# A change to a kernel

A Trainium2 kernel in raw Bass. Each change is traced through the code before it is run; then its result is given, and at the end why.

## The inputs

From the reference program:

~~~python
kernel_name = 'mk_gnn_preln_d4_gnn_r8_c3aec7'
~~~

The reference program's inputs, by name, type and shape:

~~~text
x: float32 [1250, 512]
src: int32 [20000]
dst: int32 [20000]
edge_type_2: int32 [20000]
node_vec1: float32 [1250, 1]
L0_gnn_f_w1: float32 [64, 16]
L0_gnn_f_b1: float32 [16]
L0_gnn_f_w2: float32 [16, 16]
L0_gnn_f_b2: float32 [16]
L0_gnn_s1_w: float32 [4, 16, 512]
L0_gnn_s1_b: float32 [4, 512]
L0_gnn_b1_w: float32 [4, 16, 512]
L0_gnn_b1_b: float32 [4, 512]
L0_gnn_wq: float32 [4, 512, 512]
L0_gnn_bq: float32 [4, 512]
L0_gnn_wk: float32 [4, 512, 512]
L0_gnn_bk: float32 [4, 512]
L0_gnn_wv: float32 [4, 512, 512]
L0_gnn_bv: float32 [4, 512]
L0_gnn_wo: float32 [4, 512, 512]
L0_gnn_bo: float32 [4, 512]
L0_gnn_s2_w: float32 [4, 16, 512]
L0_gnn_s2_b: float32 [4, 512]
L0_gnn_b2_w: float32 [4, 16, 512]
L0_gnn_b2_b: float32 [4, 512]
L0_gnn_m_w1: float32 [4, 512, 512]
L0_gnn_m_b1: float32 [4, 512]
L0_gnn_m_w2: float32 [4, 512, 512]
L0_gnn_m_b2: float32 [4, 512]
L1_gnn_wc: float32 [512, 512]
L1_gnn_wn: float32 [512, 512]
L1_gnn_bias: float32 [512]
L2_gnn_basis1: float32 [30, 512, 512]
L2_gnn_att1: float32 [2, 30]
L2_gnn_gate_w1: float32 [2, 512, 1]
L2_gnn_root1: float32 [512, 512]
L2_gnn_bias1: float32 [512]
L2_gnn_basis2: float32 [30, 512, 512]
L2_gnn_att2: float32 [2, 30]
L2_gnn_gate_w2: float32 [2, 512, 1]
L2_gnn_root2: float32 [512, 512]
L2_gnn_bias2: float32 [512]
L3_gnn_label: int32 [1]
L3_gnn_W1_l: float32 [512, 512]
L3_gnn_W1_r: float32 [512, 512]
L3_gnn_b1: float32 [512]
L3_gnn_W2_l: float32 [512, 512]
L3_gnn_W2_r: float32 [512, 512]
L3_gnn_b2: float32 [512]
~~~

## The kernel

This version passes the check below. Parts that the changes do not touch are left out, as marked.

~~~python
from contextlib import ExitStack
import numpy as np
import concourse.bass as bass
from concourse import mybir
F32, F32R, F16, BF16 = mybir.dt.float32, mybir.dt.float32r, mybir.dt.float16, mybir.dt.bfloat16
I32 = mybir.dt.int32
ALU, ACT, AX = mybir.AluOpType, mybir.ActivationFunctionType, mybir.AxisListType
N, D, E = 1250, 512, 20000
P = 125
T = N // P
KD = D // 128
HEADS, BLOCKS, BASES = 4, 4, 30
DH = D // HEADS
COND, FREQS = 16, 32
EC = E // P
BUCKETS = 2 * T
RUNS = 4
PLACE = T * N + 12
GROUP, STEPS = 512, 4
GROUPS = (E + BUCKETS * (GROUP - 1)) // GROUP
SLOTS = GROUPS * STEPS
QUARTER = 314
HALF = 2 * QUARTER
HALVES = (0, N - HALF)
COLS = ((0, 418), (418, 416), (834, 416))
WIDE = ((0, 512), (512, 512), (1024, 226))
EPS = 1e-5
BIG = 1.0e30
PREP = (10, 20, 30)
COND_AT = (40, 43, 46)
PARTS = {None: range(6), 0: range(0, 1), 1: range(1, 4), 2: range(4, 6), 3: range(2, 6)}
TILES_BEFORE = (4, 7)
POST_BANKS = (4, 5, 2, 6, 7)
EARLY, LATE = 18, 12
class Job:
    def __init__(self, slot, full, reuse, emptied):
        self.slot, self.full, self.reuse, self.emptied = slot, full, reuse, emptied
class Walk:
    def __init__(self):
        self.n = 0
    def take(self):
        n, self.n = self.n, self.n + 1
        return Job(n % 2, n + 1, n // 2 or None, n // 2 + 1)
def at(i, per, k):
    return i * per + k
def plan_block(w):
    g = {"proj": {}, "mrow": {}, "den": {}, "out": {}}
    def project(h, part=None):
        if h < HEADS:
            g["proj"].setdefault(h, []).extend(w.take() for _ in PARTS[part])
    def max_row(h):
        if h < HEADS:
            g["mrow"][h] = [w.take() for _ in range(3)]
# ... lines 54 to 73 left out
LIN_PER_BLOCK = _w.n
class PostWalk:
    def __init__(self):
        self.n = 0
    def take(self):
        n, self.n = self.n, self.n + 1
        k = len(POST_BANKS)
        return Job(n % k, n + 1, n // k or None, n // k + 1)
def plan_post():
    w, g = PostWalk(), {}
    def tiles(*names):
        for name in names:
            g[name] = [w.take() for _ in range(T)]
    def woven(*names):
        for name in names:
            g[name] = []
        for _ in range(T):
            for name in names:
                g[name].append(w.take())
# ... lines 93 to 99 left out
    woven(("mean3", 1), ("self3", 1))
    return g
NORM1, NORM2, TURN2, NORM3, TURN3 = range(5)
POST_NORM = {NORM1: 2 * BLOCKS, NORM2: 2 * BLOCKS + 1, NORM3: 2 * BLOCKS + 2}
MIX = ([(n, (0, 1)) for n in range(80)] + [(n, (0,)) for n in range(80, BASES * KD)]
       + [(n, (1,)) for n in range(80, BASES * KD)])
class Score:
    def __init__(self, n, kind, h, j, before):
        self.n, self.slot, self.kind, self.h, self.j, self.before = n, n % 2, kind, h, j, before
def plan_scores():
    out, last = [], [None, None]
    def add(kind, h, j):
        s = Score(len(out), kind, h, j, last[len(out) % 2])
        last[s.slot] = s
        out.append(s)
    for j in range(2 * T):
        add("max", 0, j)
    for h in range(HEADS):
        for j in range(2 * T):
            add("exp", h, j)
            if h + 1 < HEADS:
                add("max", h + 1, j)
    return out
SCORES = {(s.kind, s.h, s.j): s for s in plan_scores()}
SCORES_PER_BLOCK = len(SCORES)
EXPS = MAXES = HEADS * 2 * T
def build(nc, a, out):
    stack = ExitStack()
    with stack:
        def sem(name):
            return stack.enter_context(nc.semaphore(name))
        def sb_in(ctx):
            return lambda name, shape, dt: ctx.enter_context(nc.sbuf_tensor(name, shape, dt))
        sb = sb_in(stack)
        mixed_d = nc.dram_tensor("mixed_d", (2, D, D), F32, kind="Internal").ap()
        gate_rows_d = nc.dram_tensor("gate_rows_d", (2, 2, D), F32, kind="Internal").ap()
        ct2_d = nc.dram_tensor("ct2_d", (N, N), F16, kind="Internal").ap()
        crow_d = nc.dram_tensor("crow_d", (N, N), F16, kind="Internal").ap()
        x = sb("x", [P, T, D], F32)
        yT = sb("yT", [128, KD, N], F32)
        big = sb("big", [128, T * D], F32)
        vrow = big[0:P, :].rearrange("p (t d) -> p t d", d=D)
        hidT = big[:, 0:KD * N].rearrange("p (k n) -> p k n", n=N)
        w = [sb(f"w{s}", [128, KD, D], F32) for s in range(3)]
        ident = sb("ident", [128, 128], F32)
# ... lines 145 to 158 left out
        ps = stack.enter_context(nc.psum_tensor("ps", [128, 8 * 512], F32))
        def in_banks(p, c0):
            return ps[0:p, c0:c0 + 1024].rearrange("p (b n) -> p b n", n=512)[:, :, 0:QUARTER]
        def in_quarters(rows):
            return rows.rearrange("p (b n) -> p b n", n=QUARTER)
        def lin_ps(job, parts, n, c0=0):
            return ps[0:parts, 3072 + 512 * job.slot + c0:3072 + 512 * job.slot + c0 + n]
        def post_ps(job, parts, n, c0=0):
            b = 512 * POST_BANKS[job.slot] + c0
            return ps[0:parts, b:b + n]
        def score_ps(slot):
            return in_banks(P, slot * 1024)
        o_ps = ps[:, 2048:3072]
        o_halves = in_banks(128, 2048)
        def scale_ps(t):
            return ps[0:P, (t % 2) * 1024:(t % 2) * 1024 + D]
        def turn_ps(t):
            return ps[:, (t % 2) * 1024 + 512:(t % 2) * 1024 + 1024].rearrange("p (k n) -> p k n", k=KD)
# ... lines 177 to 196 left out
        crow_copied = sem("crow_copied")
# ... lines 198 to 223 left out
        score_full = sem("score_full")
        exp_done = sem("exp_done")
        shifted = sem("shifted")
# ... lines 227 to 229 left out
        pv_done = sem("pv_done")
        psum_done = sem("psum_done")
# ... lines 232 to 239 left out
        def turned_counts(s):
            return prob[:].rearrange("p s n -> p (s n)").bitcast(F16)[:, (s % 3) * N:(s % 3 + 1) * N]
# ... lines 242 to 244 left out
        def per_node_rows(dt, half):
            return typed[:, half * (PLACE // 2):(half + 1) * (PLACE // 2)].bitcast(dt)[:, 0:T * N].rearrange("p (t n) -> p t n", n=N)
# ... lines 247 to 308 left out
        sm("qk_hi_end", [P, 5000 - (T - 1) * D], F32)
        lite_ring = sm("lite_ring", [128, 4, D], F32)
        sm("qk_lo_end", [P, 2504 - 4 * D], F32)
        lite_acc = sm("lite_acc", [128, 2, D], F32)[:]
        mlp.close()
        att = ExitStack()
        sl = sb_in(att)
        qk_hi = sl("qk_hi", [128, 2, 2, N], F32R)
        qk_lo = sl("qk_lo", [128, 2, 2, N], F32R)
        prob = sl("prob", [P, 3, HALF], F32)
        pacc = sl("pacc", [P, N], F32)
        oT = sl("oT", [128, N], F32)
        xn = pacc[:, 0:2 * D].rearrange("p (s d) -> p s d", d=D)
        y = prob[:].rearrange("p s n -> p (s n)")[:, 0:2 * D].rearrange("p (s d) -> p s d", d=D)
        skip_x_last = prob[:].rearrange("p s n -> p (s n)")[:, 2 * D:3 * D]
        junk = pacc[:].bitcast(F16)[:, 0:N]
        cw = sl("cw", [128, 4, D], F32R)
        stage = oT[:, 0:2 * D].rearrange("p (a d) -> p a d", d=D)
        shift = sl("shift", [P, N], F32)
        bias_r = sl("bias_r", [P, D], F32R)
        two_rows = sl("two_rows", [P, P], F32R)
        bcol = sl("bcol", [128, 3, KD], F32)
        mxp = sl("mxp", [P, T, 2], F32)
        nmx = sl("nmx", [P, T], F32R)
        mx = sl("mx", [P, T], F32)
        ident_r = sl("ident_r", [P, P + 1], F32R)
        rden = sl("rden", [P, T], F32)
        att.close()
        keep.close()
        post = ExitStack()
        so = sb_in(post)
        so("ct_place", [P, PLACE], F16)
        py = so("py", [P, 2, D], F32)
        pieces = so("pieces", [P, 2, T, D], F32R)
        counts_r = so("counts_r", [P, 2, T, P], F32R)
        ct2 = so("ct2", [P, T, N], F16)
        agg_all = so("agg", [128, T * D], F32)
# ... lines 346 to 390 left out
        def _(sp):
# ... lines 392 to 399 left out
            for layer in range(2):
                for r in range(2):
                    sp.dma_start(gate_rows_d[layer, r, :].rearrange("(k p) -> k p", p=128),
                                 a["gate_w"].rearrange("p (a k r) -> a r k p", a=2, r=2)[layer, r, :, :],
                                 allow_slow_non_contiguous=True).then_inc(gate_rows_out, 16)
            sp.wait_ge(payload_ready, 1)
            sp.dma_start(noise, a["node_vec1"].partition_broadcast(2 * FREQS)).then_inc(phase_ready, 16)
# ... lines 407 to 410 left out
            def load_block(i):
                sp.dma_start(brow[:], a["brow"][i].partition_broadcast(P)).then_inc(blkc_in, 16)
                sp.dma_start(bcol[:].rearrange("p k c -> p (k c)"), a["bcol"][i]).then_inc(blkc_in, 16)
            def load_second_matrices(i):
                sp.wait_ge(cw_ready, at(i, 2, 1))
                sp.dma_start(stage, a["cw2"][i]).then_inc(stage_in, 16)
# ... lines 417 to 425 left out
            for i in range(BLOCKS):
                g = plan_block(walk)
                def load(s, name, j):
                    sp.dma_start(w[s][:], a[name][j].rearrange("(k p) n -> p k n", p=128)).then_inc(w_in[s], 16)
# ... lines 430 to 434 left out
                def basis_chunks(b0, b1):
                    for b in range(b0, b1):
                        u = i * BASES + b
                        if u >= 4:
                            sp.wait_ge(lite_used, u - 3)
                        sp.dma_start(lite_ring[:, u % 4, :], a["basis1"][b, i * 128:(i + 1) * 128, :]).then_inc(lite_in[u % 4], 16)
                sp.wait_ge(score_full, at(i, SCORES_PER_BLOCK, SCORES_PER_BLOCK))
                if i == BLOCKS - 1:
                    sp.wait_ge(pv_done, at(i, EXPS, EXPS))
                    sp.wait_ge(psum_done, at(i, EXPS, EXPS))
                    sp.dma_start(skip_x, a["x"][0:(T - 1) * P, :].rearrange("(t p) d -> p t d", p=P)).then_inc(skip_in, 16)
                    sp.dma_start(skip_x_last, a["x"][(T - 1) * P:T * P, :]).then_inc(skip_in, 16)
# ... lines 447 to 501 left out
        def _(pool):
            def drained_inc(s):
                nc.gpsimd.drain().then_inc(s, 1)
# ... lines 505 to 539 left out
            def stack_matrices(ln, loads):
                pool.wait_ge(stage_in, loads)
                mine = cw[:, 2 * ln:2 * ln + 2, :]
                nc.gpsimd.tensor_tensor(mine, stage, zcol[:].unsqueeze(1).to_broadcast([128, 2, D]), ALU.add)
                nc.gpsimd.drain()
                for rows in (slice(32, 64), slice(96, 128)):
                    nc.gpsimd.tensor_tensor(mine[rows], stage[rows], mine[rows].bitcast(F32), ALU.subtract)
                    nc.gpsimd.drain()
# ... lines 548 to 562 left out
            def tile_powers(k):
                for t in range(T):
                    pool.wait_ge(tile_var, k * T + t + 1)
                    nc.gpsimd.tensor_tensor(rstd[:, t:t + 1], var[:, t:t + 1], mhalf[:, t:t + 1], ALU.pow).then_inc(tile_rstd, 1)
            for i in range(BLOCKS):
                for half in range(2):
# ... lines 569 to 583 left out
                    for h in range(HEADS):
                        for j in range(2 * T):
# ... lines 586 to 588 left out
                            p0 = c0 - HALVES[j // T]
                            pool.wait_ge(prob_ready, at(i, EXPS, n + 1))
                            if j == 0 and h:
                                pool.wait_ge(sums_read, at(i, HEADS, h))
                            if j % T == 0:
                                nc.gpsimd.tensor_tensor(pacc[:, c0:c0 + nn], prob[:, n % 3, p0:p0 + nn],
                                                        zcol[0:P, :].to_broadcast([P, nn]), ALU.add).then_inc(psum_done, 1)
                            else:
                                pool.wait_ge(psum_done, at(i, EXPS, n))
                                nc.gpsimd.tensor_tensor(pacc[:, c0:c0 + nn], pacc[:, c0:c0 + nn], prob[:, n % 3, p0:p0 + nn],
                                                        ALU.add).then_inc(psum_done, 1)
            g = plan_post()
            def late_load(dst_, src_, job, signal):
                pool.wait_ge(post_full, job.full)
                nc.gpsimd.dma_start(dst_, src_).then_inc(signal, 16)
            def matrix(name):
                return a[name].rearrange("(k p) n -> p k n", p=128)
            def count_rows(d):
                return d.rearrange("(t p) n -> p t n", p=P)
# ... lines 608 to 622 left out
        def _(dve):
            V = nc.vector
            def statistics(count):
                V.drain()
                for t in range(T):
                    V.bn_stats(stats[:, t % 2, :], x[:, t, :])
                    V.drain()
                    V.bn_aggr(mv[:, t, :], stats[:, t % 2, :])
                V.drain()
                V.tensor_scalar(var[:], mv[:, :, 1], EPS, None, ALU.add).then_inc(var_ready, 1)
                dve.wait_ge(rstd_ready, count)
                V.scalar_tensor_tensor(out=nmr[:], in0=mv[:, :, 0], scalar=-1.0, in1=rstd[:],
                                       op0=ALU.mult, op1=ALU.mult).then_inc(norm_ready, 1)
# ... lines 636 to 716 left out
            def first_norm():
                dve.wait_ge(pre_in, 80)
                statistics(1)
                dve.wait_ge(phase_ready, 16)
                V.tensor_scalar(turns, noise, freq[:], 1.0 / 16.0, ALU.mult, ALU.mult)
                V.drain()
                V.tensor_scalar(turns, turns, quarter[:], None, ALU.add)
                V.drain()
                V.tensor_scalar(whole, turns, 12582912.0, -12582912.0, ALU.add, ALU.add)
                V.drain()
                V.tensor_tensor(turns, turns, whole, ALU.subtract)
                V.drain().then_inc(emb_ready, 1)
            def finish_silu():
                dve.wait_ge(zexp_ready, 1)
                V.tensor_scalar(zexp, zexp, 1.0, None, ALU.add)
                V.drain()
                V.reciprocal(zexp, zexp)
                V.drain()
                V.tensor_tensor(silu, z, zexp, ALU.mult)
                V.drain().then_inc(silu_ready, 1)
            for _ in range(3):
                walk.take()
            cj = [walk.take() for _ in range(3)]
            def cond_low(n):
                (c0, nn), job = COLS[n], cj[n]
                dve.wait_ge(cond_hi, n + 1)
                V.scalar_tensor_tensor(out=condS[64:128, c0:c0 + nn],
                                       in0=ps[64:128, 3072 + 512 * job.slot:3072 + 512 * job.slot + nn],
                                       scalar=fb2[64:128, :], in1=condS[64:128, c0:c0 + nn].bitcast(F32),
                                       op0=ALU.add, op1=ALU.subtract).then_inc(lin_empty[job.slot], 1)
            dve.wait_ge(edge_placed, EC)
            V.tensor_copy(es[:].rearrange("p a s -> p (a s)"), o_ps[:, 0:2 * SLOTS])
            V.memset(condS[:, N:N + 2].bitcast(F32), 0.0)
            V.memset(two_rows[:].bitcast(F32), 0.0)
            V.memset(ident_r[:].bitcast(F32), 0.0)
            V.drain()
            V.tensor_copy(ident_r[:, 0:P], ident[0:P, 0:P])
            V.memset(two_rows[0:1, :].bitcast(F32), 1.0)
            V.memset(two_rows[32:33, :].bitcast(F32), 1.0)
            V.drain().then_inc(blk_done, 1)
            for g in range(GROUPS):
                if g >= 2:
                    dve.wait_ge(onehot_used, STEPS * (g - 1))
                V.tensor_tensor(onehot_dst[:, g % 2, :, :], col_iota[:, 0:P].unsqueeze(1).to_broadcast([128, STEPS, P]),
                                es[:, 1, g * STEPS:(g + 1) * STEPS].unsqueeze(2).to_broadcast([128, STEPS, P]), ALU.is_equal)
                for j in range(STEPS):
                    n = g * STEPS + j
                    if n >= 4:
                        dve.wait_ge(onehot_used, n - 3)
                    V.tensor_scalar(onehot_src[:, n % 4, :], col_iota[:], es[:, 0, n:n + 1], None, ALU.is_equal).then_inc(onehot_ready, 1)
                if g == PREP[0]:
                    first_norm()
                if g == PREP[2]:
                    finish_silu()
                if g - 2 in COND_AT:
                    cond_low(COND_AT.index(g - 2))
            dve.wait_ge(x0_ready, T)
            def add_counts(t):
                if t == 0:
                    dve.wait_ge(bucket_placed, GROUPS)
                V.tensor_tensor(ct[:, t, :], ct[:, t, :], typed1[:, t, :], ALU.add).then_inc(ct_ready, 1)
            def mask_row(s):
                dve.wait_ge(crow_copied, s + 1)
                if s % 2 == 0:
                    dve.wait_ge(ct2_out[s // 2], 16)
                V.tensor_scalar(mneg[:, s, :], turned_counts(s), 0.0, -BIG, ALU.is_equal, ALU.mult).then_inc(mneg_ready, 1)
            def tile_statistics(t):
                V.drain()
                V.bn_stats(stats[:, t % 2, :], x[:, t, :])
                V.drain()
                V.bn_aggr(mv[:, t, :], stats[:, t % 2, :])
                V.drain()
                V.tensor_scalar(var[:, t:t + 1], mv[:, t, 1:2], EPS, None, ALU.add).then_inc(tile_var, 1)
            def tile_shift(k, t):
                dve.wait_ge(tile_rstd, k * T + t + 1)
                V.scalar_tensor_tensor(out=nmr[:, t:t + 1], in0=mv[:, t, 0:1], scalar=-1.0, in1=rstd[:, t:t + 1],
                                       op0=ALU.mult, op1=ALU.mult).then_inc(tile_norm, 1)
            def tile_scale(k, t):
                n = k * T + t
                dve.wait_ge(scale_full, n + 1)
                dve.wait_ge(xn_ready, n + 1)
                if t >= 2:
                    dve.wait_ge(turn_full, n - 1)
                V.scalar_tensor_tensor(out=y[:, t % 2, :], in0=scale_ps(t), scalar=1.0, in1=xn[:, t % 2, :],
                                       op0=ALU.add, op1=ALU.mult).then_inc(scaled_ready, 1)
            def norm_tiles(k, update, beside=None):
                for t in range(T + 2):
                    if t < T:
                        update(t)
                        tile_statistics(t)
                    if 1 <= t <= T:
                        tile_shift(k, t - 1)
                    if t >= 2:
                        tile_scale(k, t - 2)
                    if t < T and beside is not None:
                        beside(t)
            norm_tiles(0, lambda t: None)
            for i in range(BLOCKS):
                g = plan_block(walk)
                def low_parts(h, part=None, beside=None):
                    for n in PARTS[part]:
                        job = g["proj"][h][n]
                        which, (c0, nn) = n // 3, COLS[n % 3]
                        if beside is not None and n:
                            beside(n - 1)
                        dve.wait_ge(hi_ready, at(i, 6 * HEADS, 6 * h + n + 1))
                        V.scalar_tensor_tensor(out=qk_lo[:, h % 2, which, c0:c0 + nn], in0=lin_ps(job, 128, nn),
                                               scalar=bcol[:, which, h:h + 1],
                                               in1=qk_hi[:, h % 2, which, c0:c0 + nn].bitcast(F32),
                                               op0=ALU.add, op1=ALU.subtract).then_inc(lin_empty[job.slot], 1)
                def masked_max(h, j):
                    s = SCORES["max", h, j]
                    t, c0 = j // 2, HALVES[j % 2]
                    dve.wait_ge(score_full, at(i, SCORES_PER_BLOCK, s.n + 1))
                    V.tensor_tensor_reduce(out=score_ps(s.slot), in0=score_ps(s.slot), in1=in_quarters(mneg[:, t, c0:c0 + HALF]),
                                           scale=1.0, scalar=-BIG, op0=ALU.add, op1=ALU.max,
                                           accum_out=mxp[:, t, j % 2:j % 2 + 1]).then_inc(max_done, 1)
                def negate_max(h):
                    V.drain()
                    V.tensor_tensor(mx[:], mxp[:, :, 0], mxp[:, :, 1], ALU.max)
                    V.drain()
                    V.tensor_scalar(nmx[:], mx[:], -1.0, None, ALU.mult)
                    V.drain().then_inc(neg_max_ready, 1)
                def two_counts(n):
                    add_counts(2 * n)
                    add_counts(2 * n + 1)
# ... lines 843 to 861 left out
                    dve.wait_ge(edges_counted, 2)
                    V.tensor_tensor(per_out, per_out, edges_out[:, :, 1], ALU.add)
                    V.tensor_scalar(per_in[:], per_in[:], 1.0, None, ALU.max)
                    V.drain()
                    V.reciprocal(per_out, per_out)
                    V.reciprocal(per_in[:], per_in[:])
                def add_out(h, t):
                    job = g["out"][h][t]
                    dve.wait_ge(lin_full, job.full)
                    V.scalar_tensor_tensor(out=x[:, t, :], in0=lin_ps(job, P, D), scalar=rden[:, t:t + 1],
                                           in1=x[:, t, :], op0=ALU.mult, op1=ALU.add).then_inc(lin_empty[job.slot], 1)
                def shift_scores(h, j):
                    s, n = SCORES["exp", h, j], h * 2 * T + j
                    c0 = HALVES[j // T]
                    dve.wait_ge(score_full, at(i, SCORES_PER_BLOCK, s.n + 1))
                    if n >= 3:
                        dve.wait_ge(pv_done, at(i, EXPS, n - 2))
                        dve.wait_ge(psum_done, at(i, EXPS, n - 2))
                    V.tensor_tensor(in_quarters(prob[:, n % 3, :]), score_ps(s.slot), in_quarters(shift[:, c0:c0 + HALF]),
                                    ALU.add).then_inc(shifted, 1)
                if i == 0:
                    for b in range(3):
                        dve.wait_ge(crow_out[b], 16 * len(range(b, T, 3)))
                for h in range(HEADS):
                    if h == 1:
                        dve.wait_ge(xbias_done, i + 1)
                    for job in g["mrow"][h][-2:]:
                        dve.wait_ge(lin_empty[job.slot], job.emptied)
                    for j in range(2 * T):
                        n = h * 2 * T + j
                        t, c0, nn = j % T, HALVES[j // T], HALF
                        shift_scores(h, j)
                        if h + 1 < HEADS:
                            masked_max(h + 1, j)
                        dve.wait_ge(exp_done, at(i, EXPS, n + 1))
                        V.scalar_tensor_tensor(out=prob[:, n % 3, 0:nn], in0=prob[:, n % 3, 0:nn], scalar=BIG,
                                               in1=ct[:, t, c0:c0 + nn], op0=ALU.min, op1=ALU.mult).then_inc(prob_ready, 1)
                        if h and 1 <= j <= T:
                            add_out(h - 1, j - 1)
                    if h + 1 < HEADS:
                        negate_max(h + 1)
                    if h + 2 < HEADS:
                        low_parts(h + 2, 0)
                        low_parts(h + 2, 1)
                    job = g["den"][h]
                    dve.wait_ge(lin_full, job.full)
                    V.tensor_scalar(rden[:], lin_ps(job, P, T), 1.0e-30, None, ALU.max).then_inc(lin_empty[job.slot], 1)
                    V.drain()
                    V.reciprocal(rden[:], rden[:])
                    V.drain().then_inc(sums_read, 1)
                    if h + 2 < HEADS:
                        low_parts(h + 2, 2)
                def mix_lite(b0, b1):
                    for b in range(b0, b1):
                        u = i * BASES + b
                        dve.wait_ge(lite_in[u % 4], 16 * (u // 4 + 1))
                        for r in range(2):
                            scale = att_w[:, r, b:b + 1]
                            if b == 0:
                                V.tensor_scalar(lite_acc[:, r, :], lite_ring[:, u % 4, :], scale, None, ALU.mult)
                            else:
                                V.scalar_tensor_tensor(out=lite_acc[:, r, :], in0=lite_ring[:, u % 4, :], scalar=scale,
                                                       in1=lite_acc[:, r, :], op0=ALU.mult, op1=ALU.add)
# ... lines 925 to 939 left out
                def add_down(t):
                    job = g["down"][t]
                    dve.wait_ge(lin_full, job.full)
                    V.tensor_tensor(x[:, t, :], x[:, t, :], lin_ps(job, P, D), ALU.add).then_inc(lin_empty[job.slot], 1)
                def mix_at(t):
                    late = BASES - EARLY
                    mix_lite(EARLY + late * t // T, EARLY + late * (t + 1) // T)
# ... lines 947 to 978 left out
            def add_row(row, t, read):
                dve.wait_ge(row_ready, read + t + 1)
                return V.tensor_tensor(x[:, t, :], x[:, t, :], brow[:, row, :], ALU.add)
            def split_rows(jobs, scale, extra, beside=None):
                for t, job in enumerate(jobs):
                    split[0] += 1
# ... lines 985 to 995 left out
                    mix(extra)
            def add_to(rows, t, job, scale=None):
                dve.wait_ge(post_full, job.full)
                if scale is None:
                    return V.tensor_tensor(rows[:, t, :], rows[:, t, :], post_ps(job, P, D), ALU.add)
                return V.scalar_tensor_tensor(out=rows[:, t, :], in0=post_ps(job, P, D), scalar=scale, in1=rows[:, t, :],
                                              op0=ALU.mult, op1=ALU.add)
            def gate_logits(layer, t):
                dve.wait_ge(row_ready, T * (NORM2, TURN2)[layer] + t + 1)
                if t == 0:
                    dve.wait_ge(gate_rows_in[layer], 16)
                for r in range(2):
                    V.tensor_tensor_reduce(out=ps[0:P, 0:D], in0=py[:, t % 2, :], in1=gate_row[layer][:, r, :],
                                           scale=1.0, scalar=0.0, op0=ALU.mult, op1=ALU.add,
                                           accum_out=gate[:, t, r:r + 1])
                    last = V.drain()
                last.then_inc(gate_read, 1)
            def gates(layer):
                dve.wait_ge(gate_exp, layer + 1)
                V.tensor_scalar(gate[:], gate[:], 1.0, None, ALU.add)
                V.drain()
                V.reciprocal(gate[:], gate[:])
                V.drain().then_inc(gate_ready, 1)
# ... lines 1019 to 1035 left out
            def one_relation(t):
                if t == 0:
                    dve.wait_ge(counts_ready, T)
                    dve.wait_ge(ct2_in, 16)
                for k in range(2 * t, min(2 * t + 2, T)):
                    V.tensor_tensor(ct[:, k, :], ct[:, k, :], ct2[:, k, :], ALU.subtract).then_inc(ct0_ready, 1)
# ... lines 1042 to 1056 left out
            for r in range(2):
                split_rows(g["msg", 1, r], lambda t: gate[:, t, r:r + 1], 0 if r else 2,
                           None if r else lambda t: add_row(2, t, T).then_inc(pbias_done, 1))
                V.drain()
                for t, job in enumerate(g["agg", 1, r]):
# ... lines 1062 to 1088 left out
        def _(act):
            A = nc.scalar
# ... lines 1091 to 1096 left out
            for g in range(GROUPS):
                act.wait_ge(*((group_full, g) if g else (onehot_used, STEPS)))
                if g >= RUNS:
                    act.wait_ge(bucket_placed, g - RUNS + 1)
                A.activation(run[:, g % RUNS, :], ps[0:P, (g % 2) * 1536:(g % 2) * 1536 + N], ACT.Copy).then_inc(run_ready, 1)
                if g + 1 < GROUPS:
                    A.activation(carry[:, (g + 1) % 2, :], ident16[:], ACT.Copy, scale=same[0:P, g:g + 1]).then_inc(carry_ready, 1)
                if g == PREP[0]:
                    act.wait_ge(norm_ready, 1)
                    for t in range(T):
                        A.activation(x[:, t, :], x[:, t, :], ACT.Relu, bias=nmr[:, t:t + 1], scale=rstd[:, t:t + 1]).then_inc(x0_ready, 1)
                    act.wait_ge(emb_ready, 1)
                    A.activation(emb, turns, ACT.Sin, scale=6.2831850)
                    A.drain().then_inc(emb_ready, 1)
                if g == PREP[1]:
# ... lines 1112 to 1114 left out
                    A.drain()
                    A.activation(zexp, z, ACT.Exp, scale=-1.0).then_inc(zexp_ready, 1)
                if g in COND_AT:
                    (c0, nn), job = COLS[COND_AT.index(g)], cj[COND_AT.index(g)]
                    act.wait_ge(lin_full, job.full)
                    A.activation(condS[:, c0:c0 + nn], lin_ps(job, 128, nn), ACT.Identity, bias=fb2[:]).then_inc(cond_hi, 1)
            def copy_turned(s):
                act.wait_ge(crow_ps_full, s + 1)
                if s >= 3:
                    act.wait_ge(crow_out[s % 3], 16 * (s // 3))
                    act.wait_ge(mneg_ready, s - 2)
                src_ps = o_ps[0:P, :].bitcast(F16)
                for t0, nt in ((0, 8), (8, T - 8)):
                    last = A.activation(turned_counts(s)[:, t0 * P:(t0 + nt) * P].rearrange("p (t n) -> p t n", n=P),
                                        src_ps[:, t0 * 128:t0 * 128 + nt * (P + 1)].rearrange("p (t n) -> p t n", n=P + 1)[:, :, 0:P],
                                        ACT.Copy, accum_out=edges_out[:, s, t0 // 8:t0 // 8 + 1])
                last.then_inc(crow_copied, 1)
            def norm(k):
                for t in range(T + 1):
                    if t < T:
                        act.wait_ge(tile_norm, k * T + t + 1)
                        if t >= 2:
                            act.wait_ge(scaled_ready, k * T + t - 1)
                        A.activation(xn[:, t % 2, :], x[:, t, :], ACT.Identity, bias=nmr[:, t:t + 1],
                                     scale=rstd[:, t:t + 1]).then_inc(xn_ready, 1)
                    if t:
                        act.wait_ge(turn_full, k * T + t)
                        A.activation(yT[:, :, (t - 1) * P:t * P], turn_ps(t - 1)[:, :, 0:P], ACT.Copy).then_inc(turned_ready, 1)
            norm(0)
            for i in range(BLOCKS):
                g = plan_block(walk)
                act.wait_ge(blkc_in, at(i, 32, 32))
                def high_parts(h, part=None):
                    for n in PARTS[part]:
                        job = g["proj"][h][n]
                        which, (c0, nn) = n // 3, COLS[n % 3]
                        act.wait_ge(lin_full, job.full)
                        A.activation(qk_hi[:, h % 2, which, c0:c0 + nn], lin_ps(job, 128, nn), ACT.Identity,
                                     bias=bcol[:, which, h:h + 1]).then_inc(hi_ready, 1)
                def max_row(h):
                    for n, job in enumerate(g["mrow"][h]):
                        t0, t1 = 4 * n, min(4 * n + 4, T)
                        act.wait_ge(lin_full, job.full)
                        A.activation(shift[:, t0 * P:t1 * P].rearrange("o (t n) -> o t n", n=P),
                                     lin_ps(job, P, (t1 - t0) * (P + 1)).rearrange("o (t n) -> o t n", n=P + 1)[:, :, 0:P],
                                     ACT.Copy).then_inc(lin_empty[job.slot], 1)
                def copy_o(h, half):
                    act.wait_ge(pv_done, at(i, EXPS, h * 2 * T + (half + 1) * T))
                    if h == 0 and half == 0:
                        act.wait_ge(cw_ready, at(i, 2, 2))
                    if h and half == 0:
                        act.wait_ge(lin_full, g["out"][h - 1][-1].full)
                    if half:
                        act.wait_ge(o_copied, at(i, 2 * HEADS, 2 * h + 1))
                    A.activation(in_quarters(oT[:, HALVES[half]:HALVES[half] + HALF]), o_halves, ACT.Copy).then_inc(o_copied, 1)
                if i == 0:
                    act.wait_ge(bucket_placed, GROUPS)
                high_parts(0)
                A.activation(bias_r[:], brow[:, 2, :], ACT.Copy).then_inc(bias_hi, 1)
                if i == 0:
                    for t in range(T):
                        copy_turned(t)
                        A.activation(junk, ct[:, t, :], ACT.Copy, accum_out=per_in[:, t:t + 1])
                        A.drain()
                    A.drain().then_inc(edges_counted, 2)
                high_parts(1, 0)
                high_parts(1, 1)
                max_row(0)
                high_parts(1, 2)
                for h in range(HEADS):
                    for j in range(2 * T):
                        n = h * 2 * T + j
                        act.wait_ge(shifted, at(i, EXPS, n + 1))
                        A.activation(prob[:, n % 3, :], prob[:, n % 3, :], ACT.Exp, scale=DH ** -0.5).then_inc(exp_done, 1)
                        if j == T:
                            copy_o(h, 0)
                    if h + 2 < HEADS:
                        high_parts(h + 2, 0)
                    copy_o(h, 1)
                    if h + 2 < HEADS:
                        high_parts(h + 2, 1)
                    if h + 1 < HEADS:
                        max_row(h + 1)
                    if h + 2 < HEADS:
                        high_parts(h + 2, 2)
                act.wait_ge(sums_read, at(i, HEADS, HEADS))
                norm(2 * i + 1)
                for n, job in enumerate(g["up"]):
                    k, (c0, nn) = n % KD, COLS[n // KD]
                    act.wait_ge(lin_full, job.full)
                    A.activation(hidT[:, k, c0:c0 + nn], lin_ps(job, 128, nn), ACT.Relu,
                                 bias=bcol[:, 2, k:k + 1]).then_inc(lin_empty[job.slot], 1)
                    if n == 5 and i + 1 < BLOCKS:
                        act.wait_ge(stage_in, at(i, 32, 48))
                        A.activation(cw[:, 0:2, :], stage, ACT.Copy).then_inc(cw_hi, 1)
# ... lines 1210 to 1212 left out
            def row(stream, t, src_, func, ready, first):
                n = T * stream + t
                act.wait_ge(ready, first + t + 1)
                if n >= 2:
                    act.wait_ge(rows_turned, n - 1)
                if stream in (NORM2, TURN2) and t >= 2:
                    act.wait_ge(gate_read, T * (stream == TURN2) + t - 1)
                if stream in POST_NORM:
                    A.activation(py[:, t % 2, :], src_[:, t, :], func, bias=nmr[:, t:t + 1],
                                 scale=rstd[:, t:t + 1]).then_inc(row_ready, 1)
                else:
                    A.activation(py[:, t % 2, :], src_[:, t, :], func).then_inc(row_ready, 1)
            def copy_row(stream, t, to):
                act.wait_ge(rows_turned, T * stream + t + 1)
                A.activation(to[:, :, t * P:(t + 1) * P], turn_ps(t)[:, :, 0:P], ACT.Copy).then_inc(rows_copied, 1)
            converted = []
            def convert_counts(counts, gathers, t):
                n = len(converted)
                if n >= 2:
                    act.wait_ge(post_full, converted[n - 2].full)
                A.activation(counts_r[:, n % 2, :, :], counts[:, :, t * P:(t + 1) * P], ACT.Copy).then_inc(counts_ready, 1)
                converted.append(gathers[t])
            def high_parts_and_counts(jobs, counts, gathers, scale=None, rows=None, signal=None):
                for t, job in enumerate(jobs):
                    act.wait_ge(post_full, job.full)
                    A.activation(pieces[:, 0, t, :], post_ps(job, P, D), ACT.Copy,
                                 scale=1.0 if scale is None else scale(t)).then_inc(first_piece, 1)
                    if t >= T - 3 and t < T - 1:
                        if t == T - 3 and signal is not None:
# ... lines 1242 to 1253 left out
            def gate_power(layer):
                act.wait_ge(gate_read, T * (layer + 1))
                A.activation(gate[:].rearrange("p t r -> p (t r)"), gate[:].rearrange("p t r -> p (t r)"), ACT.Exp, scale=-1.0)
                A.drain().then_inc(gate_exp, 1)
                act.wait_ge(gate_ready, layer + 1)
            def normed(stream):
                return tile_norm, T * POST_NORM[stream]
# ... lines 1261 to 1279 left out
        def _(pe):
            mm = nc.tensor.matmul
            walk = Walk()
            def reuse(job):
                if job.reuse is not None:
                    pe.wait_ge(lin_empty[job.slot], job.reuse)
            jb, jt = walk.take(), walk.take()
            pe.wait_ge(consts_set, 1)
            pe.wait_ge(ecount_ready, 1)
            mm(lin_ps(jb, P, BUCKETS), tri[:], cnt[:], start=True, stop=True).then_inc(lin_full, 1)
            mm(lin_ps(jt, 128, BUCKETS), ones_sq[:], cnt[:], start=True, stop=True).then_inc(lin_full, 1)
            hj = [walk.take() for _ in range(3)]
            cj = [walk.take() for _ in range(3)]
# ... lines 1293 to 1297 left out
            for g in range(GROUPS):
# ... lines 1299 to 1314 left out
                if g == PREP[1]:
                    pe.wait_ge(pre_in, 80)
                    pe.wait_ge(emb_ready, 2)
                    for (c0, nn), job in zip(COLS, hj):
                        reuse(job)
                        mm(lin_ps(job, COND, nn), fw1[:], emb[:, c0:c0 + nn], start=True, stop=True).then_inc(lin_full, 1)
                if g in COND_AT:
                    pe.wait_ge(silu_ready, 1)
                    (c0, nn), job = COLS[COND_AT.index(g)], cj[COND_AT.index(g)]
                    reuse(job)
                    mm(lin_ps(job, 128, nn), fw2[:], silu[:, c0:c0 + nn], start=True, stop=True).then_inc(lin_full, 1)
            pe.wait_ge(run_ready, GROUPS)
            def turn_counts(s):
                if s:
                    pe.wait_ge(crow_copied, s)
                dst_ps = o_ps[0:P, :].bitcast(F16)
                for t in range(T):
                    if s == 0:
                        pe.wait_ge(ct_ready, t + 1)
                    c0 = t * (P + 1) if t < 8 else 1024 + (t - 8) * (P + 1)
                    last = nc.tensor.transpose(dst_ps[:, c0:c0 + P], ct[:, t, s * P:(s + 1) * P], ident16[:])
                last.then_inc(crow_ps_full, 1)
            def row_product(job, lhs, t, weight):
                reuse(job)
                for k in range(KD):
                    last = mm(lin_ps(job, P, D), lhs[:, k, t * P:(t + 1) * P], weight[:, k, :],
                              start=(k == 0), stop=(k == KD - 1))
                last.then_inc(lin_full, 1)
            def col_product(job, lhs, chunk, weight, m):
                c0, nn = COLS[chunk]
                reuse(job)
                for k in range(KD):
                    last = mm(lin_ps(job, 128, nn), weight[:, k, m * 128:(m + 1) * 128], lhs[:, k, c0:c0 + nn],
                              start=(k == 0), stop=(k == KD - 1))
                last.then_inc(lin_full, 1)
            def norm_scale(k, t):
                ln = k % 2
                mm(scale_ps(t), condS[:, t * P:(t + 1) * P], cw[:, 2 * ln, :], start=True, stop=True).then_inc(scale_full, 1)
            def norm_turn(k, t):
                ln, n = k % 2, k * T + t
                pe.wait_ge(scaled_ready, n + 1)
                if t >= 2:
                    pe.wait_ge(turned_ready, n - 1)
                for c in range(KD):
                    o = turn_ps(t)[:, c, 0:P + 1]
                    mm(o, cw[:, 2 * ln + 1, c * 128:(c + 1) * 128], condS[:, t * P:(t + 1) * P + 1],
                       start=True, stop=False)
                    last = mm(o[:, 0:P], y[:, t % 2, c * 128:(c + 1) * 128], ident[0:P, 0:P], start=False, stop=True)
                last.then_inc(turn_full, 1)
# ... lines 1364 to 1380 left out
            def first_products(i, g):
                def product(n):
                    if n == 0:
                        pe.wait_ge(w_in[1], at(i, 32, 16))
                    col_product(g["proj"][0][n], yT, n, w[1], 0)
                return product
            def turn(stream, t):
                n = T * stream + t
                pe.wait_ge(row_ready, n + 1)
                if n >= 2:
                    pe.wait_ge(rows_copied, n - 1)
                for k in range(KD):
                    last = nc.tensor.transpose(turn_ps(t)[:, k, 0:P], py[:, t % 2, k * 128:(k + 1) * 128], ident[0:P, 0:P])
                last.then_inc(rows_turned, 1)
            blocks = [plan_block(walk) for _ in range(BLOCKS)]
            norm_tiles(0, lambda t: None, first_products(0, blocks[0]))
            for i in range(BLOCKS):
                g = blocks[i]
                def project(h, part=None):
                    for n in PARTS[part]:
                        if h == 0 and n == 3:
                            pe.wait_ge(w_in[2], at(i, 32, 16))
                        col_product(g["proj"][h][n], yT, n % 3, w[1 + n // 3], h)
                def projected(h):
                    for job in g["proj"][h][-2:]:
                        pe.wait_ge(lin_empty[job.slot], job.emptied)
                def slot_free(s):
                    if s.before is not None:
                        b = s.before
                        if b.kind == "max":
                            pe.wait_ge(max_done, at(i, MAXES, b.h * 2 * T + b.j + 1))
                        else:
                            pe.wait_ge(shifted, at(i, EXPS, b.h * 2 * T + b.j + 1))
                def max_scores(h, j):
                    s = SCORES["max", h, j]
                    t = j // 2
                    slot_free(s)
                    for b in range(2):
                        c0 = HALVES[j % 2] + b * QUARTER
                        last = mm(score_ps(s.slot)[:, b, :], qk_hi[:, h % 2, 0, t * P:(t + 1) * P],
                                  qk_hi[:, h % 2, 1, c0:c0 + QUARTER], start=True, stop=True)
                    last.then_inc(score_full, 1)
                def exp_scores(h, j):
                    s = SCORES["exp", h, j]
                    t = j % T
                    slot_free(s)
                    rows = slice(t * P, (t + 1) * P)
                    hi, lo = qk_hi[:, h % 2, :, :], qk_lo[:, h % 2, :, :]
                    for b in range(2):
                        c0 = HALVES[j // T] + b * QUARTER
                        cols = slice(c0, c0 + QUARTER)
                        o = score_ps(s.slot)[:, b, :]
                        mm(o, hi[:, 1, rows], hi[:, 0, cols], start=True, stop=False)
                        mm(o, hi[:, 1, rows], lo[:, 0, cols], start=False, stop=False)
                        last = mm(o, lo[:, 1, rows], hi[:, 0, cols], start=False, stop=True)
                    last.then_inc(score_full, 1)
                def weighted_values(h, j):
                    n, t = h * 2 * T + j, j % T
                    pe.wait_ge(prob_ready, at(i, EXPS, n + 1))
                    if t == 0 and n >= T:
                        pe.wait_ge(o_copied, at(i, 2 * HEADS, n // T))
                    for b in range(2):
                        last = mm(o_halves[:, b, :], vrow[:, t, h * DH:(h + 1) * DH],
                                  prob[:, n % 3, b * QUARTER:(b + 1) * QUARTER],
                                  start=(t == 0), stop=(t == T - 1))
                    last.then_inc(pv_done, 1)
                def max_row(h):
                    pe.wait_ge(neg_max_ready, at(i, HEADS, h + 1))
                    for n, job in enumerate(g["mrow"][h]):
                        reuse(job)
                        tiles = range(4 * n, min(4 * n + 4, T))
                        for t in tiles:
                            last = mm(lin_ps(job, P, P + 1, (t - 4 * n) * (P + 1)), nmx[:, t:t + 1].to_broadcast([P, P]), ident_r[:],
                                      start=True, stop=True)
                        last.then_inc(lin_full, 1)
                project(0, 3)
                pe.wait_ge(w_in[0], at(i, 32, 16))
                for t, job in enumerate(g["v"]):
                    if i == 0 and t == 0:
                        turn_counts(0)
                    row_product(job, yT, t, w[0])
# ... lines 1462 to 1473 left out
                def attended(h, t):
                    job = g["out"][h][t]
                    reuse(job)
                    mm(lin_ps(job, P, D), oT[:, t * P:(t + 1) * P], w[0][:, h, :], start=True, stop=True).then_inc(lin_full, 1)
                for h in range(HEADS):
                    for j in range(2 * T):
# ... lines 1480 to 1501 left out
                    reuse(job)
                    pe.wait_ge(psum_done, at(i, EXPS, (h + 1) * 2 * T))
                    for t in range(T):
                        last = mm(lin_ps(job, P, 1, t), pacc[:, t * P:(t + 1) * P], ones_f[0:P, 0:1], start=True, stop=True)
# ... lines 1506 to 1509 left out
                def up(n):
                    if n == 0:
                        pe.wait_ge(w_in[1], at(i, 32, 32))
                    col_product(g["up"][n], yT, n // KD, w[1], n % KD)
# ... lines 1514 to 1520 left out
                def down(t):
                    job = g["down"][t]
                    reuse(job)
                    mm(lin_ps(job, P, D), two_rows[:], bias_r[:], start=True, stop=False)
                    for k in range(KD):
                        last = mm(lin_ps(job, P, D), hidT[:, k, t * P:(t + 1) * P], w[2][:, k, :],
                                  start=False, stop=(k == KD - 1))
                    last.then_inc(lin_full, 1)
# ... lines 1529 to 1537 left out
            def post_reuse(job):
                if job.reuse is not None:
                    pe.wait_ge(post_empty[job.slot], job.reuse)
                elif job.slot >= 3:
                    for before in blocks[-1]["down"][-2:]:
                        pe.wait_ge(lin_empty[before.slot], before.emptied)
            def post_product(job, lhs, t, weight):
                post_reuse(job)
                for k in range(KD):
                    last = mm(post_ps(job, P, D), lhs[:, k, t * P:(t + 1) * P], weight[:, k, :],
                              start=(k == 0), stop=(k == KD - 1))
                last.then_inc(post_full, 1)
            def products(name, lhs, weight, stream, first_late):
                for t, job in enumerate(g[name]):
                    if stream is not None:
                        pe.wait_ge(rows_copied, T * stream + t + 1)
                    post_product(job, lhs, t, weight)
                    if stream is not None and t < 2 and T + t - 2 >= first_late:
                        turn(stream, T + t - 2)
# ... lines 1557 to 1608 left out
def kernel(**inputs):
# ... lines 1610 to 1649 left out
    aps = {k: nc.dram_tensor("in_" + k, v.shape, mybir.dt.from_np(v.dtype), kind="ExternalInput").ap()
           for k, v in arrays.items()}
    out = nc.dram_tensor("out", (N, D), F32, kind="ExternalOutput").ap()
# ... lines 1653 to 1655 left out
~~~

## The check

Each version is built for the chip and then run in the instruction-level simulator with its race detector on. The run must end, and the outputs must be finite and agree with the reference within bounds. A version can fail by a data race, a semaphore race, a deadlock, NaN or inf, wrong values, a read of memory that it has not written, or a refusal by the build. The simulator fills memory that was never written with NaN and refuses most reads of bytes that still belong to an earlier tile.

## Change 1, to the kernel above

~~~diff
--- before.py
+++ after.py
@@ -123,6 +123,14 @@
 SCORES = {(s.kind, s.h, s.j): s for s in plan_scores()}
 SCORES_PER_BLOCK = len(SCORES)
 EXPS = MAXES = HEADS * 2 * T
+def subtracted(h, j):
+    return h == HEADS - 1 or (h > 0 and j < T) or j % 2 == 1
+SHIFT_NO = {}
+for _h in range(HEADS):
+    for _j in range(2 * T):
+        if subtracted(_h, _j):
+            SHIFT_NO[_h, _j] = len(SHIFT_NO) + 1
+SHIFTS = len(SHIFT_NO)
 def build(nc, a, out):
     stack = ExitStack()
     with stack:
@@ -324,7 +332,8 @@
         junk = pacc[:].bitcast(F16)[:, 0:N]
         cw = sl("cw", [128, 4, D], F32R)
         stage = oT[:, 0:2 * D].rearrange("p (a d) -> p a d", d=D)
-        shift = sl("shift", [P, N], F32)
+        shift = sl("shift", [P, N], F32R)
+        first_row = sl("first_row", [P, P], F32R)
         bias_r = sl("bias_r", [P, D], F32R)
         two_rows = sl("two_rows", [P, P], F32R)
         bcol = sl("bcol", [128, 3, KD], F32)
@@ -749,8 +758,10 @@
             V.memset(condS[:, N:N + 2].bitcast(F32), 0.0)
             V.memset(two_rows[:].bitcast(F32), 0.0)
             V.memset(ident_r[:].bitcast(F32), 0.0)
+            V.memset(first_row[:].bitcast(F32), 0.0)
             V.drain()
             V.tensor_copy(ident_r[:, 0:P], ident[0:P, 0:P])
+            V.memset(first_row[0:1, :].bitcast(F32), 1.0)
             V.memset(two_rows[0:1, :].bitcast(F32), 1.0)
             V.memset(two_rows[32:33, :].bitcast(F32), 1.0)
             V.drain().then_inc(blk_done, 1)
@@ -877,7 +888,7 @@
                     if n >= 3:
                         dve.wait_ge(pv_done, at(i, EXPS, n - 2))
                         dve.wait_ge(psum_done, at(i, EXPS, n - 2))
-                    V.tensor_tensor(in_quarters(prob[:, n % 3, :]), score_ps(s.slot), in_quarters(shift[:, c0:c0 + HALF]),
+                    V.tensor_tensor(in_quarters(prob[:, n % 3, :]), score_ps(s.slot), in_quarters(shift[:, c0:c0 + HALF].bitcast(F32)),
                                     ALU.add).then_inc(shifted, 1)
                 if i == 0:
                     for b in range(3):
@@ -890,7 +901,8 @@
                     for j in range(2 * T):
                         n = h * 2 * T + j
                         t, c0, nn = j % T, HALVES[j // T], HALF
-                        shift_scores(h, j)
+                        if subtracted(h, j):
+                            shift_scores(h, j)
                         if h + 1 < HEADS:
                             masked_max(h + 1, j)
                         dve.wait_ge(exp_done, at(i, EXPS, n + 1))
@@ -1184,8 +1196,17 @@
                 for h in range(HEADS):
                     for j in range(2 * T):
                         n = h * 2 * T + j
-                        act.wait_ge(shifted, at(i, EXPS, n + 1))
-                        A.activation(prob[:, n % 3, :], prob[:, n % 3, :], ACT.Exp, scale=DH ** -0.5).then_inc(exp_done, 1)
+                        if subtracted(h, j):
+                            act.wait_ge(shifted, at(i, SHIFTS, SHIFT_NO[h, j]))
+                            A.activation(prob[:, n % 3, :], prob[:, n % 3, :], ACT.Exp, scale=DH ** -0.5).then_inc(exp_done, 1)
+                        else:
+                            s = SCORES["exp", h, j]
+                            act.wait_ge(score_full, at(i, SCORES_PER_BLOCK, s.n + 1))
+                            if n >= 3:
+                                act.wait_ge(pv_done, at(i, EXPS, n - 2))
+                                act.wait_ge(psum_done, at(i, EXPS, n - 2))
+                            A.activation(in_quarters(prob[:, n % 3, :]), score_ps(s.slot), ACT.Exp,
+                                         scale=DH ** -0.5).then_inc(exp_done, 1)
                         if j == T:
                             copy_o(h, 0)
                     if h + 2 < HEADS:
@@ -1410,7 +1431,10 @@
                         if b.kind == "max":
                             pe.wait_ge(max_done, at(i, MAXES, b.h * 2 * T + b.j + 1))
                         else:
-                            pe.wait_ge(shifted, at(i, EXPS, b.h * 2 * T + b.j + 1))
+                            if subtracted(b.h, b.j):
+                                pe.wait_ge(shifted, at(i, SHIFTS, SHIFT_NO[b.h, b.j]))
+                            else:
+                                pe.wait_ge(exp_done, at(i, EXPS, b.h * 2 * T + b.j + 1))
                 def max_scores(h, j):
                     s = SCORES["max", h, j]
                     t = j // 2
@@ -1432,7 +1456,9 @@
                         o = score_ps(s.slot)[:, b, :]
                         mm(o, hi[:, 1, rows], hi[:, 0, cols], start=True, stop=False)
                         mm(o, hi[:, 1, rows], lo[:, 0, cols], start=False, stop=False)
-                        last = mm(o, lo[:, 1, rows], hi[:, 0, cols], start=False, stop=True)
+                        last = mm(o, lo[:, 1, rows], hi[:, 0, cols], start=False, stop=subtracted(h, j))
+                        if not subtracted(h, j):
+                            last = mm(o, first_row[:], shift[:, cols], start=False, stop=True)
                     last.then_inc(score_full, 1)
                 def weighted_values(h, j):
                     n, t = h * 2 * T + j, j % T
~~~

### Trace

1. The hunks, in order.
- `subtracted(h, j)`, `SHIFT_NO`, `SHIFTS`: host tables.
- `shift` becomes F32R; `first_row` [P, P] F32R is added between `shift` and `bias_r`.
- DVE memsets of `first_row` are added in the setup.
- `shift_scores` reads `shift` through a bitcast.
- The DVE loop calls `shift_scores` only where `subtracted`.
- The ACT loop: subtracted steps wait `shifted` by `SHIFT_NO`; the others wait `score_full`, `pv_done`, `psum_done`, and write `prob` straight from PSUM.
- `slot_free` on PE waits `shifted` or `exp_done`.
- `exp_scores` gains a fourth matmul, `first_row` by `shift`, where not subtracted.

2. Tables. T = 10. Head 0: odd j are subtracted, so 10. Heads 1 and 2: j = 0..9 plus 11, 13, 15, 17, 19, so 15 each. Head 3: 20. SHIFTS = 60. DVE increments `shifted` in the (h, j) order in which `SHIFT_NO` was numbered, so SHIFT_NO[0,1] = 1, [0,19] = 10, [1,0] = 11, [3,19] = 60. `at(i, SHIFTS, ...)` agrees with 60 increments a block; the counts hold.

3. Arithmetic of the fourth matmul. `first_row` is 1 in row 0 and 0 elsewhere, so the product is `shift[0, cols]` on every output partition. `max_row` puts the same values on every partition, each being an `nmx` entry, already F32R, times the identity. K = 125, M = 125, N = 314, one bank, with `start=False, stop=True` after `stop=False`. The values equal those of the old DVE add. All P rows of `shift` are written in ten tiles of 125 columns. The operands are SBUF and the output is PSUM, which TensorE allows.

4. Initialisation of `first_row`: memset 0 to all, `V.drain()`, row 0 to 1, then `V.drain().then_inc(blk_done, 1)`, as with `two_rows`. It takes the place `bias_r` had and moves the later buffers by about 500 bytes. Whether an early buffer overlaps it depends on left-out allocations, as does the space total; neither can be decided here.

5. Does PE read `shift` before ACT has written it? For (1, 10), the previous user of slot 0 is exp(1, 9), which is subtracted; `slot_free` waits `shifted`, and DVE waited `lin_empty` of `g["mrow"][1][-2:]` before its head. That is covered. For (0, 0) the previous user is max(0, 18), so `slot_free` gives only `max_done` 19. If PE issues project(1, 2) after `max_row(0)`, as the ACT order suggests, the two `reuse` waits cover the last two mrow jobs, and the third mrow job's own reuse covers the first. The PE lines there are left out, so this stays open but plausible.

6. Is `shift` overwritten too soon? ACT's `max_row(1)` follows exp(0, 19), for which it waited `shifted`, and exp(0, 18), for which it waited `score_full` after PE's read. Both readers are done. Head 2 is alike, and head 3 reads only on DVE.

7. PSUM slots. Exp scores of heads 0 to 2 have even numbers (20 + 2j in head 0), hence slot 0, banks 0 and 1; max scores of the next head use slot 1, banks 2 and 3. ACT reading slot 0 beside DVE in slot 1 touches different banks. PE rewrites slot 0 for exp(0, 1) only after `exp_done` 1. No collision.

8. Deadlock. exp(0, 13) on PE needs `exp_done` 13, whose ACT instruction stands behind `copy_o(0, 0)`, needing `pv_done` 10, thus weighted values of j = 9. That is well before score 13 unless PE runs far ahead. For n = 2 or less there is no reuse wait; for n = 4 ACT wants `pv_done` 2, the same threshold as the old DVE wait. No cycle appears.

9. Waits that went away with the moved write. Formerly the first writer of `prob` in each head was DVE's `shift_scores`. For block 0, DVE's program has in front of it: `if i == 0: for b in range(3): dve.wait_ge(crow_out[b], 16 * len(range(b, T, 3)))`. What does it protect? `turned_counts(s)` is a view of `prob` as F16, at `(s % 3) * N`: bytes 0 to 2499 for s = 9, 2500 to 4999 for s = 7, 5000 to 7499 for s = 8. A DMA, signalled by `crow_out`, carries these out.

10. Who writes `prob` first now? (0, 0) is not subtracted: h = 0, j = 0 even. ACT executes `act.wait_ge(score_full, at(0, SCORES_PER_BLOCK, 21))`; n = 0, so neither `pv_done` nor `psum_done` is waited. It then writes `prob[:, 0, :]`, bytes 0 to 2511. That overlaps all of `turned_counts(9)` and the first 12 bytes of `turned_counts(7)`.

11. Does ACT know the DMA of s = 9 is finished? `copy_turned(9)` waited `crow_out[0]` for 16 * 3 = 48, the transfers of s = 0, 3, 6. Slot 0 carries s = 0, 3, 6, 9, so the last needs 64. `crow_out[1]` was last waited on ACT at s = 7 for 32, while s = 7's own completion gives 48. No printed ACT wait reaches 64 or 48.

12. Is there a transitive order? `score_full` 21 comes from PE, which waited `max_done` 19, from DVE's `masked_max(0, 18)`. That comes after the mask rows, so DVE's own read of `turned_counts(9)` is finished. But DVE waits `crow_out` only at the printed place just before `for h in range(HEADS)`, and nothing it signals after that wait is needed for PE's exp(0, 0) or ACT's first exp. `max_row(0)` needs `neg_max_ready`, for the head-0 maxima, also before it. The Trainium skill's DMA page gives only the completion semaphore at its full count as proof that a transfer has finished; elapsed time between ACT's copy and its exp is no order. A left-out wait could add one, but the printed DVE wait was placed for this very hazard.

13. Later trips. (0, 1) goes through DVE, after all three `crow_out` waits. ACT's (0, 2) write follows its wait on `shifted` 1, so it is ordered. (0, 4) waits `pv_done` 2 and `psum_done` 2, which cover buffer 1's last readers at n = 1. In blocks 1 to 3, `prob` was `y`, and ACT waited `turn_full` for every tile in `norm`. The fault is confined to block 0, n = 0.

14. Weighing. The arithmetic, counts and banks hold; the space, the early overlay of `first_row` and the first read of `shift` cannot be settled. The printed fault is ACT's overwrite of `prob` slot 0 while the outgoing count-row DMA still owns those bytes by any semaphore ACT has seen. A race detector working from semaphore order should report it. The forecast is a data race at the first exp of block 0.

Verdict before the run: it fails with a data race (chance of passing: 8 in 100).

### Result

The version failed with a data race.

~~~text
RaceCondition: Single-core race (core 0)
WRITE(prob) without proper synchronization with prior op READ(prob) that updates crow_out0 to 64, but this WRITE only waited on crow_out0 >= 48. The prior op is SDMA packets on HWDGE queue of SP (qSPDynamicHW) engines 0,1,2,3,4 (#35 on engine 0).
Prior Instruction I-101 :  SP DMACopy wait:S[crow_copied]>=10 out=[dt.float16@crow_d_set+1406250:[[1250, 125], [1, 1250]]] in=[dt.float16@prob_set:[[3768, 125], [1, 1250]]] queue=qSPDynamicHW mode=Copy oob_is_err=True cce_op=AluOpType.bypass single_packet=False ant_dge_precooked=True  update:S[crow_out0]+=16
Current Instruction I-10989 : ACT Activation wait:S[score_full]>=21 out=[dt.float32@prob_set:[[1884, 125], [1, 628]]] in=[dt.float32@ps_set:[[4096, 125], [512, 2], [1, 314]], 0, 0.08838834764831845, 0] func=ActivationFunctionType.Exp  update:S[exp_done]++1
~~~

## Trying a fix

Steps 9 to 12 found it: I-10989 is the ACT exp (0, 0) writing `prob`; I-101 is the outgoing `turned_counts(9)` DMA completing at `crow_out0` 64, while ACT has waited only 48. ACT needs DVE's full `crow_out` waits before its head loop; later writes then follow them.

~~~diff
--- before.py
+++ after.py
@@ -1194,4 +1194,7 @@
                 max_row(0)
                 high_parts(1, 2)
+                if i == 0:
+                    for b in range(3):
+                        act.wait_ge(crow_out[b], 16 * len(range(b, T, 3)))
                 for h in range(HEADS):
                     for j in range(2 * T):
~~~

The waits reach 64, 48 and 48, the full counts, so every outgoing row has been read before ACT's first write of `prob`. Before the change this exp already depended on them through `shifted`, so no cycle is added, and no space is used. Two risks remain hidden in left-out lines: PE's order between `max_row(0)` and its first read of `shift`, and PE's lookahead around `copy_o`. The failing run did reach the first exp, which speaks for the former. Chance of passing: 77 in 100.

The patched version passed the check.

The pass bears out the missing order: with the waits, ACT's first direct write of `prob` follows the transfers. The patch cures the fault and keeps the change whole; it was not run on a chip. The wait for `crow_out[2]` is more than that first write needs, since it touches bytes 0 to 2511 only. No printed line needs another mend.

## Why change 1 failed

The rule comes from the Trainium skill's DMA page: a transfer is known to have finished only when its semaphore has reached the full count. Before the change DVE's `shift_scores` wrote `prob` first, behind the `crow_out` waits, and ACT's exp followed through `shifted`. A chip is exposed too: if the transfer is still reading, exponentials can go into `crow_d` as counts. Elapsed time may hide it.

The trace in hindsight. Steps 9 to 12 decided it and hold: the view's bytes, the new first writer, the count that ACT lacked and the missing transitive order. The build settled the space doubt of step 4. The early place of `first_row` and PE's first read of `shift` in (0, 0), steps 4 and 5, rested on left-out lines; the patched version keeps both and passes, so neither was a fault under the check. The patched version also passes step 8's question of a deadlock with ACT's new waits in place.

To carry over. When the first write to a reused buffer moves to another engine, list the one-time waits that stood before the old writer, DMA completion counts above all, and check that the new writer is ordered after each of them that guards bytes it writes, by its own wait or through a signal raised after such a wait.
